# A change to a kernel

A Trainium2 kernel in Tile for eight cores. Each change is traced through the code before it is run; then its result is given, and at the end why.

## The inputs

From the reference program:

~~~python
kernel_name = 'mk_adj_preln_d1_adj_256_281715'
_drawn_inputs = setup_float32
def setup_float32(seed: int = 0):
    np.random.seed(seed)
    _w = jnp.asarray
    def _rec_inputs():
        import jax
        import jax.numpy as jnp
        _gk = jax.random.key(0)
        x = -0.0005207 + 1.001 * jax.random.normal(jax.random.fold_in(_gk, 1), (8192, 256), jnp.float32)
        _a = jax.random.bernoulli(jax.random.fold_in(_gk, 2), 0.00195312, (8192, 8192))
        _a = jnp.logical_or(_a, jnp.eye(8192, dtype=bool))
        _af = _a.astype(jnp.float32)
        adj = _af
        return x, adj
    x, adj = _rec_inputs()
    def _L0_gnn_setup():
        import jax, jax.numpy as jnp
        import numpy as np
        N = 8192
        F = 256
        NEG_INF = -9000000000000000.0
        ALPHA = 0.2
        THRESH = 1e-06
        key = jax.random.key(0)
        k1, k2, k3, k4 = jax.random.split(key, 4)
        x = jax.random.normal(k1, (N, F), jnp.float32)
        h0 = jax.random.normal(k2, (N, F), jnp.float32)
        limit = float(np.sqrt(6.0 / (2 * F + 1)) * 1.414)
        a = jax.random.uniform(k3, (2 * F, 1), jnp.float32, -limit, limit)
        temp = jnp.zeros((5,), jnp.float32)
        adj = jax.random.bernoulli(k4, 0.005, (N, N)).astype(jnp.float32)
        adj = jnp.maximum(adj, jnp.eye(N, dtype=jnp.float32))
        return {'x': x, 'h0': h0, 'a': a, 'temp': temp, 'adj': adj, 'l': 1}
    _L0_gnn_all = _L0_gnn_setup()
    _L0_gnn_in = {k: v for k, v in _L0_gnn_all.items() if k in ('h0', 'a', 'temp', )}
    del _L0_gnn_all
    return {
        "x": x,
        "adj": adj,
        "L0_gnn_h0": _L0_gnn_in["h0"],
        "L0_gnn_a": _L0_gnn_in["a"],
        "L0_gnn_temp": _L0_gnn_in["temp"],
    }
def setup_float32(seed=0):
    import zlib
    import numpy as np
    out = dict(_drawn_inputs(seed))
    spreads = {'L0_gnn_temp': (0.0, 0.8)}
    factors = {}
    for name, (base, spread) in spreads.items():
        noise = np.random.default_rng([zlib.crc32(name.encode()), seed]).standard_normal(out[name].shape)
        drawn = base * np.exp(spread * noise) if base else spread * noise
        out[name] = jnp.asarray(drawn.astype(out[name].dtype))
    for name, factor in factors.items():
        out[name] = (out[name] * factor).astype(out[name].dtype)
    return out
def setup_inputs():
    return {k: jnp.asarray(v).astype(jnp.bfloat16) for k, v in setup_float32(0).items()}
~~~

## The kernel

This version passes the check below.

~~~python
import math
import concourse.tile as tile
from concourse import bass, mybir
F32 = mybir.dt.float32
BF = mybir.dt.bfloat16
I16 = mybir.dt.int16
I32 = mybir.dt.int32
A = mybir.AluOpType
AF = mybir.ActivationFunctionType
AX = mybir.AxisListType
P = 128
F = 256
T = 8
R = 8
C = 64
HW = 258
EPS = 1e-5
THRESH = 1e-6
CLAMP = 20.0
LSC = -53.0 * math.log(2.0)
ND = 3
NSTEP = 8
def input_shard_spec():
    rows = ("core_a", "core_b", "hbm")
    return {
        "x": (rows, None),
        "adj": (rows, None),
        "L0_gnn_h0": (rows, None),
    }
def kernel(tc: tile.TileContext, ins: dict, outs: list) -> None:
    nc = tc.nc
    x, adj, h0, a_in, temp = (
        ins["x"], ins["adj"], ins["L0_gnn_h0"], ins["L0_gnn_a"], ins["L0_gnn_temp"])
    out = outs[0]
    groups = [list(range(8))]
    E = mybir.EngineType
    with tc.manual_schedule(engines={E.PE, E.Activation, E.DVE}), tc.sbuf_pool(name="wp", bufs=1) as wp, tc.sbuf_pool(name="cp", bufs=1) as cp, \
            tc.sbuf_pool(name="hp", bufs=1) as hp:
        W = [wp.tile([P, 8, T * P], BF, name=f"W{s}") for s in range(NSTEP)]
        rbc = cp.tile([P, T * P], BF, name="rbc")
        ident = cp.tile([P, P], F32, name="ident")
        identb = cp.tile([P, P], BF, name="identb")
        onec = cp.tile([P, 1], F32, name="onec")
        onesb = cp.tile([P, 32], BF, name="onesb")
        pack = cp.tile([P, 16], BF, name="pack")
        sel = cp.tile([P, 4], F32, name="sel")
        avec = cp.tile([P, C], F32, name="avec")
        bvec = cp.tile([P, C], F32, name="bvec")
        msgf = cp.tile([P, T * HW // 2], F32, name="msgf")
        coe = cp.tile([P, 8], F32, name="coe")
        kk = cp.tile([P, 8], F32, name="kk")
        inv = cp.tile([P, T], F32, name="inv")
        rs = cp.tile([P, T], F32, name="rs")
        cst = cp.tile([P, 8], F32, name="cst")
        iv2, kr = kk[:, 4:8], cst[:, 4:8]
        msg = msgf[:].bitcast(BF)
        hv = msg.rearrange("p (t d) -> p t d", d=HW)
        hallf = hp.tile([P, R, T * HW // 2], F32, name="hallf")
        hall = hallf[:].bitcast(BF)
        def hslice(c):
            return hall[:, c // T, (c % T) * HW:(c % T) * HW + 257]
        def chunk_f32(q):
            return hallf[:, 2 * q:2 * q + 2, :].rearrange("p a b -> p (a b)").rearrange("p (r f) -> p r f", r=R)
        natd_cm = tc.sbuf_pool(name="natd", bufs=5, side="right")
        natd = natd_cm.__enter__()
        with tc.sbuf_pool(name="natp", bufs=5) as natp, \
                tc.psum_pool(name="trp", bufs=2) as trp, tc.psum_pool(name="pkp", bufs=2) as pkp:
            def pkslot():
                return pkp.tile([P, P], F32, name="pk")
            nats = {}
            signed = set()
            def load(t, s):
                pool = natd if t < ND else natp
                n = pool.tile([P, 1024], BF, name="nd" if t < ND else "np")
                nc.sync.dma_start(out=n[:], in_=adj[t * P:(t + 1) * P, s * 1024:(s + 1) * 1024])
                nats[t, s] = n
            def mask(t, s, eng):
                n = nats[t, s]
                if t < ND:
                    nc.vector.tensor_scalar(n[:], n[:], 0.0, 1.9921875, op0=A.is_gt, op1=A.mult)
                elif eng == "act":
                    nc.scalar.activation(n[:], n[:].bitcast(I16), AF.Sign, bias=cst[:, 2:3])
                    signed.add((t, s))
                else:
                    nc.vector.tensor_scalar(n[:], n[:], 0.0, None, op0=A.is_gt)
            with tc.sbuf_pool(name="s0", bufs=1) as s0:
                xs = s0.tile([P, T, F], BF, name="xs")
                xv = x.rearrange("(t p) d -> p t d", p=P)
                nc.sync.dma_start(out=xs[:, 0:4, :], in_=xv[:, 0:4, :])
                nc.scalar.dma_start(out=xs[:, 4:8, :], in_=xv[:, 4:8, :])
                abc = s0.tile([P, 2 * F], BF, name="abc")
                nc.scalar.dma_start(out=abc[:], in_=a_in.rearrange("k o -> o k").partition_broadcast(P))
                tb = s0.tile([P, 5], BF, name="tb")
                nc.scalar.dma_start(out=tb[:], in_=temp.rearrange("(o k) -> o k", o=1).partition_broadcast(P))
                for t in range(ND):
                    load(t, 0)
                for t in range(2):
                    load(t, 1)
                ones = s0.tile([P, P], F32, name="ones")
                nc.gpsimd.memset(ones[:], 1.0)
                nc.gpsimd.affine_select(out=ident[:], in_=ones[:], compare_op=A.is_equal, fill=0.0,
                                        base=0, pattern=[[-1, P]], channel_multiplier=1)
                nc.gpsimd.tensor_copy(identb[:], ident[:])
                nc.gpsimd.memset(cst[:, 0:1], LSC)
                nc.gpsimd.memset(cst[:, 1:2], EPS)
                nc.gpsimd.memset(cst[:, 2:3], -0.5)
                nc.gpsimd.memset(hv[:, :, F:F + 2], 1.0)
                nc.gpsimd.memset(onec[:], 0.5 / 32.0)
                nc.gpsimd.memset(onesb[:], 1.0)
                nc.gpsimd.memset(sel[:], 0.0)
                for g in range(ND):
                    nc.gpsimd.memset(sel[32 * g:32 * g + 32, g:g + 1], 0.5 / 32.0)
                pv = s0.tile([P, 8, 16], F32, name="pv")
                pk0 = s0.tile([P, 8, 16], F32, name="pk0")
                for k in range(8):
                    nc.gpsimd.memset(pv[:, k, :], float(2 ** k))
                nc.gpsimd.affine_select(out=pk0[:], in_=pv[:], compare_op=A.is_equal, fill=0.0,
                                        base=0, pattern=[[-16, 8], [-1, 16]], channel_multiplier=1)
                st = s0.tile([P, T, 6], F32, name="st")
                mv = s0.tile([P, T, 2], F32, name="mv")
                rstd = s0.tile([P, T], F32, name="rstd")
                nb = s0.tile([P, T], F32, name="nb")
                f1 = s0.tile([P, T], F32, name="f1")
                f2own = s0.tile([P, T], F32, name="f2own")
                junk = [s0.tile([P, F], F32, name=f"junk{k}") for k in range(4)]
                def stats(hf):
                    ts = slice(4 * hf, 4 * hf + 4)
                    for t in range(4 * hf, 4 * hf + 4):
                        nc.vector.bn_stats(st[:, t, :], xs[:, t, :])
                    for t in range(4 * hf, 4 * hf + 4):
                        nc.vector.bn_aggr(mv[:, t, :], st[:, t, :])
                    nc.scalar.activation(rstd[:, ts], mv[:, ts, 1], AF.Sqrt, bias=cst[:, 1:2])
                    nc.vector.reciprocal(rstd[:, ts], rstd[:, ts])
                    nc.vector.scalar_tensor_tensor(out=nb[:, ts], in0=mv[:, ts, 0], scalar=-1.0, in1=rstd[:, ts],
                                                   op0=A.mult, op1=A.mult)
                def act_h(t):
                    nc.scalar.activation(hv[:, t, 0:F], xs[:, t, :], AF.Relu, bias=nb[:, t:t + 1], scale=rstd[:, t:t + 1])
                def dve_h(t):
                    nc.vector.tensor_scalar(hv[:, t, 0:F], xs[:, t, :], rstd[:, t:t + 1], nb[:, t:t + 1], op0=A.mult, op1=A.add)
                    nc.vector.tensor_scalar(hv[:, t, 0:F], hv[:, t, 0:F], 0.0, None, op0=A.max)
                def dot(t, dst, o):
                    nc.vector.scalar_tensor_tensor(out=junk[t % 4][:], in0=hv[:, t, 0:F], scalar=1.0, in1=abc[:, o:o + F],
                                                   op0=A.mult, op1=A.mult, accum_out=dst[:, t:t + 1])
                warm = pkslot()
                for k in range(48):
                    nc.tensor.matmul(warm[:], lhsT=ident[:], rhs=ident[:], start=True, stop=True)
                stats(0)
                for t in range(4):
                    act_h(t)
                stats(1)
                for t in (4, 5):
                    act_h(t)
                for t in range(3):
                    dot(t, f2own, F)
                for t in (6, 7):
                    dve_h(t)
                for t in (3, 6, 7, 4, 5):
                    dot(t, f2own, F)
                f2tp = pkslot()
                nc.tensor.transpose(f2tp[0:8, :], f2own[:], ident[:])
                f2t = s0.tile([8, P], F32, name="f2t")
                nc.vector.tensor_copy(f2t[:], f2tp[0:8, :])
                f2all = s0.tile([C, P], F32, name="f2all")
                with tc.collective(replica_groups=groups, shared_outs=[hallf[:], f2all[:]], sems=2) as cc:
                    i1 = cc.remote_dma_broadcast_einops(f2all[:], f2t[:], remote_sem=cc.sems[1], repeat="R t p -> S (R t) p")
                    i0 = cc.remote_dma_broadcast_einops(hallf[:], msgf[:], remote_sem=cc.sems[0], repeat="R p f -> S p R f")
                    cc.wait_inc(cc.sems[1], i1, acquire=[f2all[:]])
                    cc.wait_inc(cc.sems[0], i0, acquire=[hallf[:]])
                for t in range(T):
                    dot(t, f1, 0)
                f1c = s0.tile([P, T], F32, name="f1c")
                nc.vector.tensor_scalar(f1c[:], f1[:], 0.8, CLAMP, op0=A.mult, op1=A.min)
                nc.vector.tensor_scalar(f1c[:], f1c[:], -CLAMP, None, op0=A.max)
                for hf in range(2):
                    psf = trp.tile([P, 512], F32, name="tr")
                    for t in range(4):
                        tt = hf * 4 + t
                        nc.tensor.matmul(psf[:, t * P:(t + 1) * P], lhsT=f1c[:, tt:tt + 1].to_broadcast([P, P]), rhs=ident[:],
                                         start=True, stop=True)
                    nc.scalar.activation(rbc[:, hf * 512:(hf + 1) * 512], psf[:], AF.Exp)
                e = s0.tile([P, 5], F32, name="e")
                nc.scalar.activation(e[:], tb[:], AF.Exp, scale=-1.0)
                with nc.allow_low_precision("exact powers of two"):
                    nc.vector.tensor_reduce(out=pack[:], in_=pk0[:].rearrange("p k n -> p n k"), axis=AX.X, op=A.add)
                for t in range(ND):
                    mask(t, 0, "dve")
                f2p = pkslot()
                nc.tensor.transpose(f2p[:, 0:C], f2all[:], ident[0:C, 0:C])
                nc.scalar.activation(avec[:], f2p[:, 0:C], AF.Exp, bias=cst[:, 0:1])
                nc.scalar.activation(bvec[:], f2p[:, 0:C], AF.Exp, bias=cst[:, 0:1], scale=0.2)
                nc.vector.tensor_scalar(e[:], e[:], 1.0, None, op0=A.add)
                nc.vector.reciprocal(coe[:, 0:5], e[:])
                om = s0.tile([P, 5], F32, name="om")
                nc.vector.tensor_scalar(om[:], coe[:, 0:5], -1.0, 1.0, op0=A.mult, op1=A.add)
                nc.vector.tensor_copy(kk[:, 0:1], om[:, 2:3])
                nc.vector.tensor_tensor(kk[:, 1:2], om[:, 1:2], coe[:, 0:1], op=A.mult)
                nc.vector.tensor_tensor(kk[:, 2:3], om[:, 1:2], om[:, 0:1], op=A.mult)
                nc.vector.tensor_scalar(kk[:, 3:4], coe[:, 3:4], -1.0, None, op0=A.mult)
            with tc.sbuf_pool(name="w2p", bufs=6) as w2p, tc.sbuf_pool(name="pkip", bufs=3) as pkip, \
                    tc.sbuf_pool(name="s1b", bufs=1) as s1b, \
                    tc.psum_pool(name="accp", bufs=3) as accp, tc.psum_pool(name="sqp", bufs=1) as sqp:
                pkis = {}
                mbp_box = [None]
                def pack_piece(t, s):
                    if s == 0:
                        pkis[t] = (mbp_box[0] if t == 6 else pkip).tile([P, C, 16], I16, name="pki")
                    n = nats.pop((t, s))
                    pk = pkslot()
                    for c in range(8):
                        nc.tensor.matmul(pk[:, c * 16:(c + 1) * 16], lhsT=n[:, c * P:(c + 1) * P], rhs=pack[:],
                                         start=True, stop=True)
                    dst = pkis[t][:, s * 8:(s + 1) * 8, :]
                    src = pk[:].rearrange("p (c k) -> p c k", k=16)
                    if (t, s) in signed:
                        nc.scalar.activation(dst, src, AF.Copy, scale=0.5, bias=127.5)
                    else:
                        nc.scalar.copy(dst, src)
                def square(t, s, eng):
                    w2 = w2p.tile([P, 8, P], BF, name="w2")
                    w = W[s][:, :, t * P:(t + 1) * P]
                    if eng == "act":
                        nc.scalar.activation(w2[:], w, AF.Square)
                    else:
                        nc.gpsimd.tensor_tensor(w2[:], w, w, op=A.mult)
                    return w2
                def l1(t, s, acc):
                    for c in range(8):
                        nc.tensor.matmul(acc[:, 0:257], lhsT=W[s][:, c, t * P:(t + 1) * P], rhs=hslice(s * 8 + c),
                                         start=(s == 0 and c == 0), stop=(s == NSTEP - 1 and c == 7))
                def scaled(t, acc):
                    nc.vector.reciprocal(inv[:, t:t + 1], acc[:, 256:257])
                    tmp = w2p.tile([P, 8, P], BF, name="w2")[:].rearrange("p c i -> p (c i)").bitcast(F32)
                    nc.scalar.activation(tmp[:, 0:F], acc[:, 0:F], AF.Copy, scale=inv[:, t:t + 1])
                    return tmp
                def epilogue(t, n, ssum, tmps):
                    ts = slice(t, t + n)
                    nc.vector.tensor_tensor(iv2[:, 0:n], inv[:, ts], inv[:, ts], op=A.mult)
                    nc.vector.tensor_tensor(rs[:, ts], ssum[:, 0:n], iv2[:, 0:n], op=A.mult)
                    nc.vector.tensor_scalar(kr[:, 0:n], rs[:, ts], -1.0, kk[:, 0:1], op0=A.mult, op1=A.add)
                    for k in range(n):
                        ft, cl = tmps[k][:, 0:F], tmps[k][:, F:2 * F]
                        nc.vector.scalar_tensor_tensor(out=ft, in0=hv[:, t + k, 0:F], scalar=kr[:, k:k + 1], in1=ft,
                                                       op0=A.mult, op1=A.add)
                        nc.vector.tensor_scalar(cl, ft, THRESH, -THRESH, op0=A.min, op1=A.max)
                        nc.gpsimd.tensor_tensor(hv[:, t + k, 0:F], ft, cl, op=A.subtract)
                def sqevac(sq):
                    sqs = s1b.tile([P, 512], F32, name="sqs")
                    nc.scalar.copy(sqs[:], sq[:])
                    return sqs
                def sqsum(sqs, rhs):
                    ssum = pkslot()
                    n = rhs.shape[-1]
                    for k in range(4):
                        nc.tensor.matmul(ssum[:, 0:n], lhsT=sqs[:, k * P:(k + 1) * P], rhs=rhs, start=(k == 0), stop=(k == 3))
                    return ssum
                accs = [accp.tile([P, 512], F32, name="acc") for _ in range(ND)]
                sq = sqp.tile([P, 512], F32, name="sq")
                nc.vector.memset(sq[96:128, :], 0.0)
                def sqmm1(s, w2s):
                    for j in range(2):
                        for t in range(ND):
                            nc.tensor.matmul(sq[32 * t:32 * t + 32, :], lhsT=onesb[:], rhs=w2s[t][:, 4 * j:4 * j + 4, :],
                                             start=(s == 0 and j == 0), stop=(s == NSTEP - 1 and j == 1),
                                             tile_position=(0, 32 * t))
                nextload = [(t, s) for s in range(1, NSTEP) for t in range(ND)][2:]
                prev = None
                plist = [[(t, s) for t in (3, 4, 5)] for s in range(NSTEP)] + [[]]
                for ts in plist[0]:
                    load(*ts)
                for ts in plist[0]:
                    mask(*ts, "act")
                for s in range(NSTEP):
                    for ts in plist[s + 1]:
                        load(*ts)
                    for c in range(8):
                        cc_ = s * 8 + c
                        nc.vector.tensor_scalar(W[s][:, c, :], rbc[:], avec[:, cc_:cc_ + 1], bvec[:, cc_:cc_ + 1],
                                                op0=A.mult, op1=A.max)
                    trs = []
                    def direct(t):
                        n = nats.pop((t, s))
                        tr = trp.tile([P, 1024], BF, name="tr")
                        for c in range(8):
                            nc.tensor.transpose(tr[:, c * P:(c + 1) * P], n[:, c * P:(c + 1) * P], identb[:])
                        trs.append(tr)
                        if nextload:
                            load(*nextload.pop(0))
                    def apply(t):
                        w = W[s][:].bitcast(I32)[:, :, t * 64:(t + 1) * 64]
                        nc.vector.tensor_tensor(w, trs[t][:].bitcast(I32).rearrange("p (c i) -> p c i", i=64), w, op=A.bitwise_and)
                        if s + 1 < NSTEP:
                            mask(t, s + 1, "dve")
                    direct(0)
                    direct(1)
                    for ts in plist[s]:
                        pack_piece(*ts)
                    for ts in plist[s + 1]:
                        mask(*ts, "act")
                    if prev is not None:
                        for t in range(ND):
                            l1(t, s - 1, accs[t])
                        sqmm1(s - 1, prev)
                    apply(0)
                    direct(2)
                    apply(1)
                    apply(2)
                    prev = [square(t, s, "act" if t == 2 or (t == 1 and s == NSTEP - 1) else "pool") for t in range(ND)]
                for t in range(ND):
                    l1(t, NSTEP - 1, accs[t])
                sqmm1(NSTEP - 1, prev)
                natd_cm.__exit__(None, None, None)
                mbp_cm = tc.sbuf_pool(name="mbp", bufs=1, side="right")
                mbp = mbp_cm.__enter__()
                mbp_box[0] = mbp
                def unpack_mult(t, b):
                    if b % 2 == 0:
                        mbs[0] = mbp.tile([P, 32, P], I16, name="mb")
                        for k in range(8):
                            nc.vector.tensor_scalar(mbs[0][:, :, k * 16:(k + 1) * 16], pkis[t][:, b * 16:(b + 2) * 16, :], 1 << k, None,
                                                    op0=A.bitwise_and)
                    for g in range(2):
                        w = W[2 * b + g][:, :, t * P:(t + 1) * P]
                        o = (b % 2) * 16 + g * 8
                        nc.vector.tensor_tensor(w, mbs[0][:, o:o + 8, :], w, op=A.mult)
                mbs = [None]
                steps = [(t, b) for t in range(ND, T) for b in range(4)]
                pieces = {}
                for k in range(NSTEP):
                    pieces[k] = (6, k)
                    pieces[k + 8] = (7, k)
                w2q = {}
                accq = {}
                def produce(n):
                    t, b = steps[n]
                    unpack_mult(t, b)
                    w2q[n] = [square(t, 2 * b, "act"), square(t, 2 * b + 1, "pool" if t < T - 1 else "act")]
                def squares_mm(n):
                    t, b = steps[n]
                    if b == 0:
                        accq[t, "sq"] = sqp.tile([P, 512], F32, name="sq")
                    sqt = accq[t, "sq"]
                    w2s = w2q.pop(n)
                    for g in range(4):
                        nc.tensor.matmul(sqt[32 * g:32 * g + 32, :], lhsT=onesb[:],
                                         rhs=w2s[g // 2][:, (g % 2) * 4:(g % 2) * 4 + 4, :],
                                         start=(b == 0), stop=(b == 3), tile_position=(0, 32 * g))
                    if b == 3:
                        accq[t, "sqs"] = sqevac(sqt)
                def close_tile(t):
                    ssum = sqsum(accq[t, "sqs"], onec[:, 0:1])
                    epilogue(t, 1, ssum, [accq[t, "tmp"]])
                sqs0 = sqevac(sq)
                produce(0)
                produce(1)
                for k in range(2):
                    load(*pieces[k])
                    mask(*pieces[k], "act")
                for n, (t, b) in enumerate(steps):
                    if n + 2 in pieces:
                        load(*pieces[n + 2])
                        mask(*pieces[n + 2], "act")
                    if b == 0:
                        accq[t] = trp.tile([P, 512], F32, name="tr")
                        if t == ND:
                            tmp0 = [scaled(tt, accs[tt]) for tt in range(ND)]
                        else:
                            accq[t - 1, "tmp"] = scaled(t - 1, accq[t - 1])
                    for s in (2 * b, 2 * b + 1):
                        l1(t, s, accq[t])
                    if n > 0:
                        squares_mm(n - 1)
                    if n in pieces:
                        pack_piece(*pieces[n])
                    if n + 2 < len(steps):
                        produce(n + 2)
                    if b == 1:
                        if t == ND:
                            ssum = sqsum(sqs0, sel[:, 0:ND])
                            epilogue(0, ND, ssum, tmp0)
                        else:
                            close_tile(t - 1)
                    if t == T - 1 and b == 0:
                        with tc.collective(replica_groups=groups, shared_outs=[chunk_f32(0)], sems=1) as cc:
                            i0 = cc.remote_dma_broadcast_einops(chunk_f32(0), msgf[:, 0:HW], remote_sem=cc.sems[0],
                                                                repeat="R p f -> S p R f")
                            cc.wait_inc(cc.sems[0], i0, acquire=[chunk_f32(0)])
                accq[T - 1, "tmp"] = scaled(T - 1, accq[T - 1])
                squares_mm(len(steps) - 1)
                close_tile(T - 1)
        mbp_cm.__exit__(None, None, None)
        with tc.sbuf_pool(name="s2", bufs=1) as s2, tc.sbuf_pool(name="s2b", bufs=2) as s2b, \
                tc.sbuf_pool(name="s3", bufs=2) as s3, tc.psum_pool(name="ac2", bufs=1) as ac2:
            xo = s2.tile([P, T, F], BF, name="xo")
            nc.scalar.dma_start(out=xo[:], in_=x.rearrange("(t p) d -> p t d", p=P))
            h0s = s2.tile([P, T, F], BF, name="h0s")
            nc.scalar.dma_start(out=h0s[:], in_=h0.rearrange("(t p) d -> p t d", p=P))
            rest = hallf[:, 2:8, :]
            with tc.collective(replica_groups=groups, shared_outs=[rest], sems=3) as cc:
                incs = []
                for q in range(1, 4):
                    incs.append(cc.remote_dma_broadcast_einops(chunk_f32(q), msgf[:, q * HW:(q + 1) * HW], remote_sem=cc.sems[q - 1],
                                                               repeat="R p f -> S p R f"))
                for q in range(1, 4):
                    cc.wait_inc(cc.sems[q - 1], incs[q - 1], acquire=[chunk_f32(q)])
            outown = s2.tile([P, T, F // 2], F32, name="outown")
            gg = s2.tile([P, T], F32, name="gg")
            al = s2.tile([P, T], F32, name="al")
            nc.vector.tensor_scalar(gg[:], rs[:], coe[:, 1:2], kk[:, 1:2], op0=A.mult, op1=A.add)
            nc.vector.tensor_scalar(al[:], gg[:], kk[:, 3:4], coe[:, 1:2], op0=A.mult, op1=A.add)
            nc.vector.tensor_tensor(al[:], al[:], inv[:], op=A.mult)
            be = s2.tile([P, T, F], F32, name="be")
            def feat(c):
                r, t = c // T, c % T
                q = t // 2
                v = hall[:, 2 * q:2 * q + 2, :].rearrange("p a b -> p (a b)")
                o = (r * 2 + t % 2) * HW
                return v[:, o:o + F]
            def l2(acc, t, q, first, last):
                cs = [r * T + 2 * q + j for r in range(R) for j in range(2)]
                for n, c in enumerate(cs):
                    nc.tensor.matmul(acc[:, 0:F], lhsT=W[c // 8][:, c % 8, t * P:(t + 1) * P], rhs=feat(c),
                                     start=(first and n == 0), stop=(last and n == 15))
            def fin(acc, t):
                nc.vector.scalar_tensor_tensor(out=outown[:, t, :].bitcast(BF), in0=acc[:, 0:F], scalar=al[:, t:t + 1], in1=be[:, t, :],
                                               op0=A.mult, op1=A.add)
            def prep(t):
                nc.vector.scalar_tensor_tensor(out=be[:, t, :], in0=h0s[:, t, :], scalar=kk[:, 2:3], in1=xo[:, t, :], op0=A.mult, op1=A.add)
                nc.vector.scalar_tensor_tensor(out=be[:, t, :], in0=hv[:, t, 0:F], scalar=gg[:, t:t + 1], in1=be[:, t, :], op0=A.mult, op1=A.add)
            def send(t0, n):
                ob = s3.tile([P, R, n * F // 2], F32, name="ob")
                with tc.collective(replica_groups=groups, shared_outs=[ob[:]], sems=1) as cc:
                    i0 = cc.remote_dma_broadcast_einops(ob[:], outown[:, t0:t0 + n, :].rearrange("p t d -> p (t d)"),
                                                        remote_sem=cc.sems[0], repeat="R p f -> S p R f")
                    cc.wait_inc(cc.sems[0], i0, acquire=[ob[:]])
                ov = out.rearrange("(r t p) d -> p r t d", p=P, t=T)
                for j in range(n):
                    eng = nc.sync if (t0 + j) % 2 == 0 else nc.scalar
                    eng.dma_start(out=ov[:, :, t0 + j, :], in_=ob[:, :, j * F // 2:(j + 1) * F // 2].bitcast(BF))
            for t in range(T):
                prep(t)
            acc4 = [ac2.tile([P, 512], F32, name=f"a{t}") for t in range(4)]
            for q in range(4):
                for t in range(4):
                    l2(acc4[t], t, q, q == 0, q == 3)
            for t in range(4):
                fin(acc4[t], t)
            send(0, 2)
            send(2, 2)
            for t in range(4, T):
                acc = ac2.tile([P, 512], F32, name=f"a{t}")
                for q in range(4):
                    l2(acc, t, q, q == 0, q == 3)
                fin(acc, t)
                send(t, 1)
~~~

## The check

Each version is built for the chip and then run in the instruction-level simulator with its race detector on. The run must end, and the outputs must be finite and agree with the reference within bounds. A version can fail by a data race, a semaphore race, a deadlock, NaN or inf, wrong values, a read of memory that it has not written, or a refusal by the build. The simulator fills memory that was never written with NaN and refuses most reads of bytes that still belong to an earlier tile. Tile gives a tile its slot at its first write; tiles of one tag take their slots in the order in which the code first writes them, while other ready work may be reordered; a deadlock over slots is found when the kernel is built.

## Change 1, to the kernel above

~~~diff
--- before.py
+++ after.py
@@ -18,7 +18,7 @@
 THRESH = 1e-6
 CLAMP = 20.0
 LSC = -53.0 * math.log(2.0)
-ND = 3
+ND = 4
 NSTEP = 8
 def input_shard_spec():
     rows = ("core_a", "core_b", "hbm")
@@ -40,10 +40,8 @@
         rbc = cp.tile([P, T * P], BF, name="rbc")
         ident = cp.tile([P, P], F32, name="ident")
         identb = cp.tile([P, P], BF, name="identb")
-        onec = cp.tile([P, 1], F32, name="onec")
-        onesb = cp.tile([P, 32], BF, name="onesb")
+        halfb = cp.tile([P, 2], BF, name="halfb")
         pack = cp.tile([P, 16], BF, name="pack")
-        sel = cp.tile([P, 4], F32, name="sel")
         avec = cp.tile([P, C], F32, name="avec")
         bvec = cp.tile([P, C], F32, name="bvec")
         msgf = cp.tile([P, T * HW // 2], F32, name="msgf")
@@ -61,10 +59,10 @@
             return hall[:, c // T, (c % T) * HW:(c % T) * HW + 257]
         def chunk_f32(q):
             return hallf[:, 2 * q:2 * q + 2, :].rearrange("p a b -> p (a b)").rearrange("p (r f) -> p r f", r=R)
-        natd_cm = tc.sbuf_pool(name="natd", bufs=5, side="right")
+        natd_cm = tc.sbuf_pool(name="natd", bufs=6, side="right")
         natd = natd_cm.__enter__()
         with tc.sbuf_pool(name="natp", bufs=5) as natp, \
-                tc.psum_pool(name="trp", bufs=2) as trp, tc.psum_pool(name="pkp", bufs=2) as pkp:
+                tc.psum_pool(name="trp", bufs=3) as trp, tc.psum_pool(name="pkp", bufs=1) as pkp:
             def pkslot():
                 return pkp.tile([P, P], F32, name="pk")
             nats = {}
@@ -94,8 +92,8 @@
                 nc.scalar.dma_start(out=tb[:], in_=temp.rearrange("(o k) -> o k", o=1).partition_broadcast(P))
                 for t in range(ND):
                     load(t, 0)
-                for t in range(2):
-                    load(t, 1)
+                load(0, 1)
+                load(1, 1)
                 ones = s0.tile([P, P], F32, name="ones")
                 nc.gpsimd.memset(ones[:], 1.0)
                 nc.gpsimd.affine_select(out=ident[:], in_=ones[:], compare_op=A.is_equal, fill=0.0,
@@ -105,11 +103,7 @@
                 nc.gpsimd.memset(cst[:, 1:2], EPS)
                 nc.gpsimd.memset(cst[:, 2:3], -0.5)
                 nc.gpsimd.memset(hv[:, :, F:F + 2], 1.0)
-                nc.gpsimd.memset(onec[:], 0.5 / 32.0)
-                nc.gpsimd.memset(onesb[:], 1.0)
-                nc.gpsimd.memset(sel[:], 0.0)
-                for g in range(ND):
-                    nc.gpsimd.memset(sel[32 * g:32 * g + 32, g:g + 1], 0.5 / 32.0)
+                nc.gpsimd.memset(halfb[:], 0.5)
                 pv = s0.tile([P, 8, 16], F32, name="pv")
                 pk0 = s0.tile([P, 8, 16], F32, name="pk0")
                 for k in range(8):
@@ -142,8 +136,8 @@
                     nc.vector.scalar_tensor_tensor(out=junk[t % 4][:], in0=hv[:, t, 0:F], scalar=1.0, in1=abc[:, o:o + F],
                                                    op0=A.mult, op1=A.mult, accum_out=dst[:, t:t + 1])
                 warm = pkslot()
-                for k in range(48):
-                    nc.tensor.matmul(warm[:], lhsT=ident[:], rhs=ident[:], start=True, stop=True)
+                for k in range(60):
+                    nc.tensor.matmul(warm[:], lhsT=identb[:], rhs=identb[:], start=True, stop=True)
                 stats(0)
                 for t in range(4):
                     act_h(t)
@@ -197,13 +191,12 @@
                 nc.vector.tensor_tensor(kk[:, 2:3], om[:, 1:2], om[:, 0:1], op=A.mult)
                 nc.vector.tensor_scalar(kk[:, 3:4], coe[:, 3:4], -1.0, None, op0=A.mult)
             with tc.sbuf_pool(name="w2p", bufs=6) as w2p, tc.sbuf_pool(name="pkip", bufs=3) as pkip, \
-                    tc.sbuf_pool(name="s1b", bufs=1) as s1b, \
-                    tc.psum_pool(name="accp", bufs=3) as accp, tc.psum_pool(name="sqp", bufs=1) as sqp:
+                    tc.psum_pool(name="accp", bufs=ND) as accp:
                 pkis = {}
                 mbp_box = [None]
                 def pack_piece(t, s):
                     if s == 0:
-                        pkis[t] = (mbp_box[0] if t == 6 else pkip).tile([P, C, 16], I16, name="pki")
+                        pkis[t] = (mbp_box[0] if t == 7 else pkip).tile([P, C, 16], I16, name="pki")
                     n = nats.pop((t, s))
                     pk = pkslot()
                     for c in range(8):
@@ -232,10 +225,11 @@
                     tmp = w2p.tile([P, 8, P], BF, name="w2")[:].rearrange("p c i -> p (c i)").bitcast(F32)
                     nc.scalar.activation(tmp[:, 0:F], acc[:, 0:F], AF.Copy, scale=inv[:, t:t + 1])
                     return tmp
-                def epilogue(t, n, ssum, tmps):
+                def epilogue(t, n, sqa, tmps):
                     ts = slice(t, t + n)
                     nc.vector.tensor_tensor(iv2[:, 0:n], inv[:, ts], inv[:, ts], op=A.mult)
-                    nc.vector.tensor_tensor(rs[:, ts], ssum[:, 0:n], iv2[:, 0:n], op=A.mult)
+                    for k in range(n):
+                        nc.vector.tensor_tensor(rs[:, t + k:t + k + 1], sqa[k][:, 257:258], iv2[:, k:k + 1], op=A.mult)
                     nc.vector.tensor_scalar(kr[:, 0:n], rs[:, ts], -1.0, kk[:, 0:1], op0=A.mult, op1=A.add)
                     for k in range(n):
                         ft, cl = tmps[k][:, 0:F], tmps[k][:, F:2 * F]
@@ -243,28 +237,14 @@
                                                        op0=A.mult, op1=A.add)
                         nc.vector.tensor_scalar(cl, ft, THRESH, -THRESH, op0=A.min, op1=A.max)
                         nc.gpsimd.tensor_tensor(hv[:, t + k, 0:F], ft, cl, op=A.subtract)
-                def sqevac(sq):
-                    sqs = s1b.tile([P, 512], F32, name="sqs")
-                    nc.scalar.copy(sqs[:], sq[:])
-                    return sqs
-                def sqsum(sqs, rhs):
-                    ssum = pkslot()
-                    n = rhs.shape[-1]
-                    for k in range(4):
-                        nc.tensor.matmul(ssum[:, 0:n], lhsT=sqs[:, k * P:(k + 1) * P], rhs=rhs, start=(k == 0), stop=(k == 3))
-                    return ssum
+                def sqmm(s, w2, acc):
+                    for c in range(8):
+                        nc.tensor.matmul(acc[:, 257:258], lhsT=w2[:, c, :], rhs=halfb[:, 0:1], start=False,
+                                         stop=(s == NSTEP - 1 and c == 7), skip_group_check=True)
                 accs = [accp.tile([P, 512], F32, name="acc") for _ in range(ND)]
-                sq = sqp.tile([P, 512], F32, name="sq")
-                nc.vector.memset(sq[96:128, :], 0.0)
-                def sqmm1(s, w2s):
-                    for j in range(2):
-                        for t in range(ND):
-                            nc.tensor.matmul(sq[32 * t:32 * t + 32, :], lhsT=onesb[:], rhs=w2s[t][:, 4 * j:4 * j + 4, :],
-                                             start=(s == 0 and j == 0), stop=(s == NSTEP - 1 and j == 1),
-                                             tile_position=(0, 32 * t))
                 nextload = [(t, s) for s in range(1, NSTEP) for t in range(ND)][2:]
                 prev = None
-                plist = [[(t, s) for t in (3, 4, 5)] for s in range(NSTEP)] + [[]]
+                plist = [[(t, s) for t in (4, 5, 6)] for s in range(NSTEP)] + [[]]
                 for ts in plist[0]:
                     load(*ts)
                 for ts in plist[0]:
@@ -290,24 +270,32 @@
                         nc.vector.tensor_tensor(w, trs[t][:].bitcast(I32).rearrange("p (c i) -> p c i", i=64), w, op=A.bitwise_and)
                         if s + 1 < NSTEP:
                             mask(t, s + 1, "dve")
+                    pk_q = list(plist[s])
+                    def one_pack():
+                        if pk_q:
+                            pack_piece(*pk_q.pop(0))
                     direct(0)
                     direct(1)
-                    for ts in plist[s]:
-                        pack_piece(*ts)
+                    direct(2)
+                    one_pack()
                     for ts in plist[s + 1]:
                         mask(*ts, "act")
-                    if prev is not None:
+                    if s > 0:
+                        l1(0, s - 1, accs[0])
+                        one_pack()
+                        l1(1, s - 1, accs[1])
+                    apply(0)
+                    direct(3)
+                    one_pack()
+                    one_pack()
+                    if s > 0:
+                        for t in range(2, ND):
+                            l1(t, s - 1, accs[t])
                         for t in range(ND):
-                            l1(t, s - 1, accs[t])
-                        sqmm1(s - 1, prev)
-                    apply(0)
-                    direct(2)
-                    apply(1)
-                    apply(2)
-                    prev = [square(t, s, "act" if t == 2 or (t == 1 and s == NSTEP - 1) else "pool") for t in range(ND)]
-                for t in range(ND):
-                    l1(t, NSTEP - 1, accs[t])
-                sqmm1(NSTEP - 1, prev)
+                            sqmm(s - 1, prev[t], accs[t])
+                    for t in range(1, ND):
+                        apply(t)
+                    prev = [square(t, s, "act" if t % 2 else "pool") for t in range(ND)]
                 natd_cm.__exit__(None, None, None)
                 mbp_cm = tc.sbuf_pool(name="mbp", bufs=1, side="right")
                 mbp = mbp_cm.__enter__()
@@ -326,8 +314,7 @@
                 steps = [(t, b) for t in range(ND, T) for b in range(4)]
                 pieces = {}
                 for k in range(NSTEP):
-                    pieces[k] = (6, k)
-                    pieces[k + 8] = (7, k)
+                    pieces[k] = (7, k)
                 w2q = {}
                 accq = {}
                 def produce(n):
@@ -336,22 +323,16 @@
                     w2q[n] = [square(t, 2 * b, "act"), square(t, 2 * b + 1, "pool" if t < T - 1 else "act")]
                 def squares_mm(n):
                     t, b = steps[n]
-                    if b == 0:
-                        accq[t, "sq"] = sqp.tile([P, 512], F32, name="sq")
-                    sqt = accq[t, "sq"]
-                    w2s = w2q.pop(n)
-                    for g in range(4):
-                        nc.tensor.matmul(sqt[32 * g:32 * g + 32, :], lhsT=onesb[:],
-                                         rhs=w2s[g // 2][:, (g % 2) * 4:(g % 2) * 4 + 4, :],
-                                         start=(b == 0), stop=(b == 3), tile_position=(0, 32 * g))
-                    if b == 3:
-                        accq[t, "sqs"] = sqevac(sqt)
+                    for k, w2 in enumerate(w2q.pop(n)):
+                        sqmm(2 * b + k, w2, accq[t])
                 def close_tile(t):
-                    ssum = sqsum(accq[t, "sqs"], onec[:, 0:1])
-                    epilogue(t, 1, ssum, [accq[t, "tmp"]])
-                sqs0 = sqevac(sq)
+                    epilogue(t, 1, [accq[t]], [accq[t, "tmp"]])
                 produce(0)
+                for t in range(ND):
+                    l1(t, NSTEP - 1, accs[t])
                 produce(1)
+                for t in range(ND):
+                    sqmm(NSTEP - 1, prev[t], accs[t])
                 for k in range(2):
                     load(*pieces[k])
                     mask(*pieces[k], "act")
@@ -375,8 +356,7 @@
                         produce(n + 2)
                     if b == 1:
                         if t == ND:
-                            ssum = sqsum(sqs0, sel[:, 0:ND])
-                            epilogue(0, ND, ssum, tmp0)
+                            epilogue(0, ND, accs, tmp0)
                         else:
                             close_tile(t - 1)
                     if t == T - 1 and b == 0:
~~~

### Trace

**Step 1. The hunks, in order.**
1. `ND` 3→4: loop bounds of the direct tiles, `steps`, accumulators.
2. `onec`, `onesb`, `sel` go; `halfb [P,2]` BF arrives in `cp`.
3. `natd` 5→6 slots; `trp` 2→3 banks, `pkp` 2→1.
4. First loads are written out: `load(0,1)`, `load(1,1)`.
5. Memsets: only `halfb` = 0.5.
6. Warm-up: 60 bf16 matmuls on `identb`.
7. `s1b` and `sqp` go; `accp` has ND slots; `pki` of tile 7 comes from `mbp`.
8. `epilogue` reads `sqa[k][:, 257:258]` from PSUM.
9. `sqmm` puts the square sums in column 257 of the accumulator's own bank.
10. The main loop is reordered: four directs, interleaved packs.
11. `pieces` covers tile 7 only; `squares_mm` writes `accq[t]`; `close_tile` reads it; `produce(1)` moves before `sqmm(NSTEP - 1, …)`.

**Step 2. Space.** PSUM: trp 3 + pkp 1 + accp 4 = 8 banks; `ac2` takes eight after these pools close. SBUF in phase two, per partition: W 131072, hallf 33024, cp 7652 (rbc 2048, ident 512, identb 256, halfb 4, pack 32, avec and bvec 512, msgf 4128, five small tiles 160), natd 12288, natp 10240, w2p 12288, pkip 6144. The sum is 212708, against about 208 KiB. The old sum, with `sqs` 2048 and natd 10240, was 212788, so the new one is smaller. On the right side, mb 8192 + pki 2048 = 10240, inside natd's former 12288. The fit is tight but holds.

**Step 3. Names and operands.** `onesb`, `onec`, `sel` have no remaining user. `halfb` is memset before `sqmm`, and `identb` is copied before the warm-up. `iv2 = kk[:, 4:8]` and `kr = cst[:, 4:8]` hold exactly n = 4. `rs` takes one PSUM input and one SBUF input, and the Trainium skill's PSUM page allows one PSUM tensor input. `sqmm` has K = column node and M = row i, so out[i] = 0.5·Σ w2, which is what the old 0.5/32 over 32 equal rows gave.

**Step 4. Does column 257 start from clean bits?** `l1` uses start at s = 0, c = 0 and clears the whole bank's bits; its own writes set columns 0 to 256 only. The first `sqmm` follows it on PE (step s = 1 for `accs`, n+1 for `accq`), finds a clear bit and overwrites; later ones add. No second start touches the bank. The values are right.

**Step 5. natd and natp slots.** Six natd tiles: (0..3,0), (0,1), (1,1). `direct(0)` at s = 0 frees one and loads (2,1); `direct(3)` loads (1,2). The step ends with (0..3,1), (0,2), (1,2), so six again; the 26 entries of `nextload` run out in the last steps. natp: 3 old + 3 new = 6 on 5 slots. The sixth load needs (4,s) released; the first `one_pack` does that before the masks on ACT. At s = 0 `one_pack` is called 3 times and later 4 times, for 3 entries. All pieces are packed.

**Step 6. trp and pk in the main loop.** Directs 0, 1, 2 fill three slots; `direct(3)` follows `apply(0)`. At s+1 the slots come from `apply(1)`, `apply(2)`, `apply(3)` of s, which DVE issues without needing later PE work. The single pk bank waits for ACT's copy, and each copy precedes the squares on ACT. No cycle here.

**Step 7. w2 slots at the turn of the phases.** Tag `w2` has 6 slots. prev holds 4, `produce(0)` 2. `produce(1)` waits for `sqmm(7, prev[0])`, later in the code but on PE, which needs nothing from `produce(1)`. At n = 0, four tmps follow p0 and p1: two take prev's slots, two wait for `squares_mm(0)` at n = 1. PE reaches that after `l1(4,2)`, `l1(4,3)` and one pack into a free pk bank; the pack at n = 1 comes after it. p2 then gets p1's slots after `squares_mm(1)` or tmp slots, and p3 gets tmp slots, p1's or p2's. That resolves.

**Step 8. n = 4, the first step with t = 5, b = 0.** At n = 3 `squares_mm(2)` freed p2 and `produce(5)` took slots. Live w2 tiles are now p3a, p3b, p4a, p4b, p5a, p5b: all six. The tmps of the first epilogue are gone since n = 1. The code then writes `accq[t - 1, "tmp"] = scaled(t - 1, accq[t - 1])`, and `scaled` allocates a seventh `w2`. Which release can serve it? Only `squares_mm(3)`, later in the same iteration on PE, is the last reader of p3; p4 goes at n = 5 and p5 at n = 6, later still in PE order.

Does `squares_mm(3)` wait on `scaled(4)`? It now writes `acc[:, 257:258]` of `accq[4]`. `scaled(4)` reads `acc[:, 0:F]` of that tile on ACT, and comes first in the code. The columns are disjoint but the bank is one. Tile's tracker serializes any same-bank pair of two engines within a tensor, so the PE write waits for the ACT read.

The cycle: `scaled(4)` on ACT waits for a slot; the slot needs p3's readers in `squares_mm(3)`; those wait for `scaled(4)` to have read the bank. In the earlier version `squares_mm` wrote the separate `sq` bank, so PE could run ahead and free the slot. That escape has been removed.

**Step 9. Can order save it?** PE, Activation and DVE are in `manual_schedule`, and w2 tiles are first written in code order, so p5 holds its slots before the tmp. Pool's freedom to reorder frees nothing: p3b's only reader is PE. If disjoint columns made no dependency, PE's write would stand unordered beside ACT's read of one bank, which the Trainium skill's PSUM page calls a collision.

**Step 10. Other bank neighbours.** In the first epilogue DVE reads `accs[k]` column 257 while ACT may still be reading `accs[k]` for tmp2 or tmp3; the same tracker orders that pair, and at n = 1 ACT's slots come from `squares_mm(0)` on `accq[4]`, another bank. `accq` of 4 to 7 has three slots with two live.

**Step 11. Weighing.** The arithmetic, space and loads close. The cycle of step 8 follows from a full tag and a bank-level order, with no schedule that avoids it; a collision is the lesser alternative. The forecast is a slot deadlock, to be found when the kernel is built.

Verdict before the run: it deadlocks (chance of passing: 6 in 100).

### Result

The version deadlocked.

~~~text
concourse.bass_interp.DeadlockException: Deadlock detected!
Tile w2_1989 (needed by I-1990, InstActivation from kernel.py::226) is waiting for a slot of tag 'w2' (without tag= or offset=, a tile's tag is its name) of pool 'w2p' (bufs=6); all of that tag's slots are held by w2_1851, w2_1853, w2_1929, w2_1931, w2_1980, w2_1982.
If the tiles on a line above must be live at the same time, raise bufs= for their tag or give some of them another tag.
Core 0, ins I-2007, InstMatmult from kernel.py::242 deadlocked waiting for instruction I-1990, InstActivation from kernel.py::226 to complete in instruction I-2007
Core 0, ins I-2008, InstMatmult from kernel.py::242 deadlocked waiting for instruction I-1990, InstActivation from kernel.py::226 to complete in instruction I-2008
Core 0, ins I-2008, InstMatmult from kernel.py::242 deadlocked waiting for instruction I-2007, InstMatmult from kernel.py::242 to start in instruction I-2008
Core 0, ins I-2009, InstMatmult from kernel.py::242 deadlocked waiting for instruction I-2008, InstMatmult from kernel.py::242 to start in instruction I-2009
Core 0, ins I-2012, InstMatmult from kernel.py::242 deadlocked waiting for instruction I-1990, Ins
~~~

## Trying a fix

Step 8 of the trace found this fault. w2_1989, needed by I-1990 at line 226, is the buffer of `scaled(4, accq[4])`; the six holders are p3, p4 and p5. I-2007 at line 242 is `squares_mm(3)`, waiting for I-1990. The repair puts p3's readers ahead of that allocation.

~~~diff
--- before.py
+++ after.py
@@ -345,10 +345,10 @@
                         if t == ND:
                             tmp0 = [scaled(tt, accs[tt]) for tt in range(ND)]
-                        else:
-                            accq[t - 1, "tmp"] = scaled(t - 1, accq[t - 1])
                     for s in (2 * b, 2 * b + 1):
                         l1(t, s, accq[t])
                     if n > 0:
                         squares_mm(n - 1)
+                    if b == 0 and t > ND:
+                        accq[t - 1, "tmp"] = scaled(t - 1, accq[t - 1])
                     if n in pieces:
                         pack_piece(*pieces[n])
~~~

`squares_mm(3)` no longer waits for `scaled(4)`, so p3 frees two slots: the buffer takes one and p6a the other. p6b and p7a take p4's after n = 5, and p7b a slot of p5 or the buffer. The same holds at n = 8 and n = 12. The last `scaled` finds free slots as it stands. The risks are an unseen cycle through the single pk bank or Pool's order, or wrong values never reached before; both look small. Chance of passing: 88 in 100.

The patched version passed the check.

The run confirms that calling `scaled(t - 1, accq[t - 1])` after `squares_mm(n - 1)` ends the slot deadlock, with finite outputs within bounds; the patched version was not run on a chip. The patch cures the fault for the check and keeps the whole change. It gives up no overlap of the ACT copy in `scaled(4)` with `l1(5, 0)` and `l1(5, 1)`: with p3, p4 and p5 holding all six slots, its buffer has to wait for `squares_mm(3)` in any case, and PE issues that after both. Holding `produce(5)` back until after `scaled(4)` is another place, which no run tested.

## Why change 1 failed

The deciding rule is Tile's: two engines on one PSUM bank of one tensor are ordered in code order, whatever columns they touch. The run that deadlocked bears it out.

Before the change `tmp` also came from the six `w2` slots, but the squares went to the separate `sqp` bank. The square matmuls that free the slot did not have to wait for the read by `scaled`, so PE could run ahead and free it.

On a chip. The build stops while the instructions are being ordered, so no program exists and nothing reaches a chip.

The trace in hindsight. The forecast of a slot deadlock was right, and step 8 decided it. Step 9's conditional doubt, that disjoint columns might make no dependency, is settled: the matmul waited for the ACT read. Step 8 used the bank rule before any run; the message supplied the evidence. The pass of the patched version, which changes only the place of the later `scaled` calls, shows that the check finds no second fault behind this one.

To carry over. When a result moves into spare columns of a PSUM tile that another engine reads, add the bank-wide order to the waits, then check whether that reader needs a pool slot which only the newly ordered write, or work behind it on its engine, would release.
